# A change to a kernel

A Trainium2 kernel in raw Bass. Each change is traced through the code before it is run; then its result is given, and at the end why.

## The inputs

From the reference program:

~~~python
kernel_name = 'mk_macaron_d1_jaxref_r4_64ac9c'
~~~

The reference program's inputs, by name, type and shape:

~~~text
L0_attn_x: float32 [8, 512, 512]
L0_attn_Wq: float32 [512, 512]
L0_attn_Wk: float32 [512, 512]
L0_attn_Wv: float32 [512, 512]
L0_attn_Wo: float32 [512, 512]
L0_ffn_w_gate_up: float32 [4096, 512]
L0_ffn_w_proj: float32 [512, 2048]
~~~

## The kernel

This version passes the check below. Parts that the changes do not touch are left out, as marked.

~~~python
from contextlib import ExitStack
import math
import concourse.bass as bass
from concourse import mybir
F32 = mybir.dt.float32
F16 = mybir.dt.float16
BF16 = mybir.dt.bfloat16
U32 = mybir.dt.uint32
ALU = mybir.AluOpType
ACT = mybir.ActivationFunctionType
AX = mybir.AxisListType
RMAX = bass.bass_isa.ReduceOp.max
P = 128
HEADS = 32
# ... lines 15 to 21 stand in the diff
    H = w_proj.shape[1]
    KD, KH = D // P, H // P
    DK = D // HEADS
    NB = B * S // P
    BPS = S // P
    CH = 512
    NC = H // CH
    XS_LOG2 = 11
# ... lines 30 to 36 stand in the diff
    VS = VW + 1
    assert D == 512 and H == 2048 and DK == 16 and NC == 4 and BPS == 4
# ... lines 39 to 42 left out
    at_units = [w.rearrange("(t p) d -> p t d", p=P) for w in (Wq, Wk, Wv, Wo)]
    NGU, NWP = 2 * H // 512, D // P
# ... lines 45 to 63 stand in the diff
            return ctx.enter_context(nc.sbuf_tensor(name, shape, dt))
        def psum(name, shape):
# ... lines 66 to 78 stand in the diff
        wat_lo = [sb(f"w{n}_lo", [P, KD, D], F16) for n in "qkvo"]
        Q, K, V, O = range(4)
        stream = sb("stream", [P, RING, D], F32)
        xhat = sb("xhat", [P, D], F32)
        xh = sb("xh", [P, 2, D], F16)
        xt = {s: sb(f"xt_{s}", [P, 2, KD, P], F16) for s in "ABC"}
        hid = sb("hid", [P, 2, CH], F32)
        sq = sb("sq", [P, 2, CH], F32)
        acc = {s: sb(f"acc_{s}", [P, CH], F32) for s in "AC"}
        h_hi = sb("h_hi", [P, 3, CH], F16)
        h_lo = sb("h_lo", [P, 3, CH], F16)
        q4 = sb("q4", [P, 2, HEADS, 4, DK], F16)
        k4 = sb("k4", [P, HEADS, 4, DK], F16)
# ... lines 92 to 99 stand in the diff
        ot = sb("ot", [P, 2, KD, P], F16)
        masked = sb("masked", [P, 2, 4, 2 * P], F32)
        id32 = sb("id32", [P, P], F32)
        idb = sb("idb", [P, P], BF16)
        mask = sb("mask", [P, 2 * P], F32)
        ones = sb("ones", [P, 1], F32)
# ... lines 106 to 111 stand in the diff
        var_eps = {s: sb(f"var_eps_{s}", [P, 1], F32) for s in "ABC"}
        rstd = {s: sb(f"rstd_{s}", [P, 1], F32) for s in "ABC"}
        sq_mean = {s: sb(f"sq_mean_{s}", [P, 1], F32) for s in "AC"}
# ... lines 115 to 117 left out
        w_floor = sb("w_floor", [P, 4], F32)
        w_pow2 = sb("w_pow2", [P, 4], F32)
# ... lines 120 to 125 stand in the diff
        gu_unit_max = sb("gu_unit_max", [P, 2, NC], F32)
        gu_absmax = sb("gu_absmax", [P, 2], F32)
# ... lines 128 to 130 left out
        h_scale = sb("h_scale", [P, 1], F32)
        h_scale_u = sb("h_scale_u", [P, 1], F32)
# ... lines 133 to 139 stand in the diff
        w_keep = kt_flat[:, 3 * 2048:4 * 2048].bitcast(BF16)
# ... lines 141 to 151 stand in the diff
        w_in = [sem(f"w_in{n}") for n in (0, 1)]
        w_mag = sem("w_mag")
# ... lines 154 to 169 left out
        sc_step = sem("sc_step")
# ... lines 171 to 173 left out
        p_up = {s: sem(f"p_up_{s}") for s in "AC"}
# ... lines 175 to 181 stand in the diff
        a_tanh = {s: sem(f"a_tanh_{s}") for s in "AC"}
# ... lines 183 to 189 stand in the diff
        d_gate = {s: sem(f"d_gate_{s}") for s in "AC"}
        d_h = {s: sem(f"d_h_{s}") for s in "AC"}
# ... lines 192 to 198 stand in the diff
        d_on = sem("d_on")
        d_x1, d_x2, d_x3 = sem("d_x1"), sem("d_x2"), sem("d_x3")
# ... lines 201 to 205 left out
        g_rms = {s: sem(f"g_rms_{s}") for s in "AC"}
# ... lines 207 to 218 stand in the diff
                eng.wait_ge(s, n)
        def block_at(step, offset):
            b, rest = divmod(step - offset, 8)
            return b if rest == 0 and 0 <= b < NB else None
        def group_at(step, offset):
            n = step - offset
            return (n // 8, n % 8) if 0 <= n < 8 * NB else (None, None)
        def groups_by(step, offset):
            return min(max(step - offset + 1, 0), 8 * NB)
# ... lines 228 to 246 left out
        def split_free(eng, step, s):
# ... lines 248 to 253 left out
            eng.wait_ge(t_x["A"], 16)
        def xhat_free(eng, step):
# ... lines 256 to 261 left out
            eng.wait_ge(d_xl["A"], 1)
        def slot(b):
            return stream[:, b % RING, :]
# ... lines 265 to 270 left out
        def flat(ap):
# ... lines 272 to 279 stand in the diff
            def load_x(b):
                rows = slice(b * P, (b + 1) * P)
                sp.dma_start(slot(b), xf[rows, :]).then_inc(x_in[b % 2], 16)
            def transpose(dst, src, done):
                sp.dma_start_transpose(dst, src).then_inc(done, 16)
            def normalised_t(s, b, consumed, n):
                sp.wait_ge(d_xl[s], b + 1)
                need(sp, consumed, n)
                transpose(xt[s][:, :, :, :].rearrange("p a b c -> p (a b) c"), flat(xh[:, :, :]), t_x[s])
            load_x(0)
            for n, u in enumerate(UNITS):
# ... lines 291 to 294 left out
                if u < NGU:
                    sp.dma_start(w_raw[n % 2].rearrange("p (t d) -> p t d", t=4), gu_units[u]).then_inc(w_in[n % 2], 16)
                else:
                    sp.dma_start(w_raw[n % 2], wp_units[u - NGU]).then_inc(w_in[n % 2], 16)
            sp.wait_ge(w_parts, NTU)
            sp.dma_start(at_raw[Q], at_units[Q]).then_inc(a_in[Q], 16)
            sp.dma_start(at_raw[K], at_units[K]).then_inc(a_in[K], 16)
            for n in (0, 1):
                sp.wait_ge(w_q[n], NTU // 2)
            sp.dma_start(at_raw[V], at_units[V]).then_inc(a_in[V], 16)
            sp.dma_start(at_raw[O], at_units[O]).then_inc(a_in[O], 16)
            for b in (2, 3):
                sp.wait_ge(x_in[b % 2], 16)
                load_x(b)
            for step in range(STEPS + 1):
                b = block_at(step, Q_AT + 1)
# ... lines 311 to 317 stand in the diff
                    sp.wait_ge(a_k, b + 1)
# ... lines 319 to 331 stand in the diff
                b = block_at(step, SPLIT_C)
                if b is not None:
                    normalised_t("C", b, p_up["C"], 8 * b)
                b = block_at(step, SPLIT_A)
                if b is not None and b > 0:
                    normalised_t("A", b, p_up["A"], 8 * b)
                b = block_at(step, SPLIT_O)
                if b is not None:
                    sp.wait_ge(d_ol, b + 1)
# ... lines 341 to 343 left out
                if b is not None:
                    sp.wait_ge(d_x3, b + 1)
                    sp.dma_start(of[b * P:(b + 1) * P, :], slot(b)).then_inc(x_out, 16)
                b = block_at(step, LN_A - 8)
                if b is not None and b >= 4:
                    if b < RING:
                        sp.wait_ge(a_tr, 2)
                    else:
                        sp.wait_ge(x_out, 16 * (b - RING + 1))
                    sp.wait_ge(x_in[b % 2], 16 * (b // 2))
                    load_x(b)
            sp.wait_ge(x_out, 16 * NB)
        @block.gpsimd
        def _(pool):
            pool.memset(id32[:, :], 0.0).then_inc(consts, 1)
            pool.memset(mask[:, :], 0.0).then_inc(consts, 1)
            pool.memset(ones[:, :], 1.0).then_inc(consts, 1)
            pool.memset(neg_half[:, :], -0.5).then_inc(consts, 1)
            pool.memset(prob_bias[:, :], PROB_LOG2 * math.log(2.0)).then_inc(consts, 1)
            pool.wait_ge(consts, 5)
            pool.affine_select(out=id32[:, :], in_=id32[:, :], compare_op=ALU.not_equal, fill=1.0, base=0,
                               pattern=[[-1, P]], channel_multiplier=1).then_inc(consts, 1)
            pool.affine_select(out=mask[:, 0:P], in_=mask[:, 0:P], compare_op=ALU.is_ge, fill=NEG, base=0,
                               pattern=[[1, P]], channel_multiplier=-1).then_inc(consts, 1)
            pool.affine_select(out=mask[:, P:2 * P], in_=mask[:, P:2 * P], compare_op=ALU.is_ge, fill=NEG, base=0,
                               pattern=[[-1, P]], channel_multiplier=1).then_inc(consts, 1)
# ... lines 370 to 373 left out
            power(rstd["A"], var_eps["A"], d_ve["A"], g_rstd["A"], 0)
            pool.wait_ge(w_gmax, NGU + 1)
            pool.partition_all_reduce(gu_max[:, :], gu_absmax[:, :], P, RMAX).then_inc(w_gall, 1)
            def step_of(step):
                if step == 0:
                    for n in (0, 1):
# ... lines 380 to 387 stand in the diff
                if step == 6:
                    pool.wait_ge(d_h["A"], 2 * NC)
                    pool.memset(v[:, :, :, 2 * DK:VS], 1.0).then_inc(g_fill, 1)
                b = block_at(step, ADD_A)
                if b is not None:
                    power(rms_inv["A"], sq_mean["A"], d_sqm["A"], g_rms["A"], b)
                b = block_at(step, ADD_C)
                if b is not None:
                    power(rms_inv["C"], sq_mean["C"], d_sqm["C"], g_rms["C"], b)
# ... lines 397 to 406 left out
                if s and c > 0:
                    pool.wait_ge(a_sq[s], 4 * bf + c + 1)
                    need(pool, g_acc[s], 3 * bf + c - 1)
                    pool.tensor_tensor(out=acc[s][:, :], in0=acc[s][:, :], in1=sq[:, step % 2, :],
                                       op=ALU.add).then_inc(g_acc[s], 1)
                if s and c == 3:
                    pool.wait_ge(g_acc[s], 3 * bf + 3)
                    pool.tensor_tensor(out=acc[s][:, 0:256], in0=acc[s][:, 0:256], in1=acc[s][:, 256:512],
                                       op=ALU.add).then_inc(g_fold[s], 1)
# ... lines 416 to 430 stand in the diff
        def _(act):
            def copy(dst, src, ready, n, done, scale=1.0):
                act.wait_ge(ready, n)
                act.activation(dst, src, ACT.Copy, scale=scale).then_inc(done, 1)
            def tanh_half(s, b, c, step):
                act.wait_ge(p_up[s], 8 * b + 2 * c + 1)
                act.activation(hid[:, step % 2, :], ps_g[:, :], ACT.Tanh,
                               scale=0.5 * 2.0 ** -XS_LOG2).then_inc(a_tanh[s], 1)
# ... lines 439 to 444 left out
            def spread(n):
                act.wait_ge(w_grp, n + 1)
                need(act, w_dif, n)
                act.activation(w_wide.rearrange("p (g k) -> p g k", g=G64),
                               grp_scale[:, n % 2, :].unsqueeze(2).to_broadcast([P, G64, 64]),
                               ACT.Copy).then_inc(w_spread, 1)
            def store(n):
# ... lines 452 to 456 left out
                for half in (0, 1):
                    t = act.activation(dst[:, k * half:k * half + k, :],
                                       ps_w[n % 2][half].bitcast(BF16).rearrange("p (a b) -> p a b", a=k), ACT.Copy)
                t.then_inc(w_st, 1)
# ... lines 461 to 468 stand in the diff
            for n in range(NTU + 2):
# ... lines 470 to 477 left out
                if early_chunk(n - 2, 0) is not None:
                    c = early_chunk(n - 2, 0)
                    tanh_half("A", 0, c, c)
            def step_of(step):
                if weight_half(step, 1) is not None:
# ... lines 483 to 505 stand in the diff
                        split_free(act, step, s)
                        copy(xh[:, 0, :], xhat[:, :], d_xh[s], b + 1, a_xh[s])
                b = block_at(step, SPLIT_O)
# ... lines 509 to 530 stand in the diff
                    if sb_:
                        need(act, p_dn[sb_], 4 * bb + cb + 1)
                    copy(h_hi[:, step % 3, :], hid[:, step % 2, :], d_h[s],
                         4 * bf + c + 1 + (NC if s == "A" else 0), a_hh[s])
# ... lines 535 to 537 left out
                    if c > 0 and sa:
# ... lines 539 to 549 stand in the diff
        def _(dve):
            dve.wait_ge(consts, NCONST)
            dve.tensor_copy(idb[:, :], id32[:, :]).then_inc(ids, 1)
            def scales(n):
# ... lines 554 to 558 left out
                dve.tensor_scalar(grp_scale[:, n % 2, :], grp_sum[:, n % 2, :], 1.0 / 64, CLIP_MIN,
                                  ALU.mult, ALU.max).then_inc(w_grp, 1)
# ... lines 561 to 567 left out
            def quantise(n):
# ... lines 569 to 571 left out
                dve.tensor_tensor(out=diff, in0=w_wide, in1=w, op=ALU.subtract).then_inc(w_dif, 1)
# ... lines 573 to 577 left out
                dve.tensor_tensor(out=diff, in0=diff, in1=w_keep, op=ALU.mult).then_inc(w_step, 1)
# ... lines 579 to 581 left out
                dve.tensor_tensor(out=w_tern[n % 2], in0=diff, in1=w_sign[n % 3], op=ALU.mult).then_inc(w_q[n % 2], 1)
            def hidden_scale():
# ... lines 584 to 587 left out
                dve.tensor_scalar(gu_prod[:, :], gu_pow2[:, 0:1], gu_pow2[:, 1:2], 2.0 ** 6, ALU.mult,
                                  ALU.mult).then_inc(fs_step, 1)
# ... lines 590 to 592 left out
                dve.tensor_scalar(h_scale_u[:, :], h_scale[:, :], 0.5 * 2.0 ** (-2 * XS_LOG2), None,
                                  ALU.mult).then_inc(fs_step, 1)
                dve.tensor_tensor(out=h_scale2[:, :], in0=h_scale[:, :], in1=h_scale[:, :],
                                  op=ALU.mult).then_inc(fs_step, 1)
                dve.wait_ge(fs_step, 5)
                dve.tensor_scalar(rms_eps[:, :], h_scale2[:, :], 4.0 * RMS_EPS, None, ALU.mult).then_inc(fs_step, 1)
# ... lines 599 to 603 left out
            def attention_scales():
                dve.wait_ge(a_all, 1)
                dve.tensor_scalar(w_floor[:, :], w_max[:, :], 2.0 ** -40, None, ALU.max).then_inc(sc_step, 1)
                dve.wait_ge(sc_step, 1)
                dve.tensor_scalar(w_pow2[:, :].bitcast(U32), w_floor[:, :].bitcast(U32), 0x7F800000, None,
                                  ALU.bitwise_and).then_inc(sc_step, 1)
                dve.wait_ge(sc_step, 2)
                dve.reciprocal(w_rec[:, :], w_pow2[:, :]).then_inc(sc_step, 1)
                dve.wait_ge(sc_step, 3)
                dve.tensor_scalar(w_scale[:, :], w_rec[:, :], 2.0 ** WS_LOG2, None, ALU.mult).then_inc(sc_step, 1)
# ... lines 614 to 626 stand in the diff
                dve.wait_ge(ready, n)
                dve.bn_stats(st6[s][:, :], slot(b)).then_inc(d_st[s], 1)
# ... lines 629 to 631 left out
                dve.tensor_scalar(var_eps[s][:, :], mean_var[s][:, 1:2], LN_EPS, 2.0 ** (-2 * XS_LOG2), ALU.add,
                                  ALU.mult).then_inc(d_ve[s], 1)
            def norm_apply(s, b):
                dve.wait_ge(g_rstd[s], b + 1)
                dve.tensor_scalar(xhat[:, :], slot(b), mean_var[s][:, 0:1], rstd[s][:, 0:1],
                                  ALU.subtract, ALU.mult).then_inc(d_xh[s], 1)
            def take_lo(dst, src, hi, ready, n, done):
                dve.wait_ge(ready, n)
                dve.tensor_tensor(out=dst, in0=src, in1=hi, op=ALU.subtract).then_inc(done, 1)
            def take_scaled_lo(dst, src, hi, ready, n, done, scale):
                dve.wait_ge(ready, n)
                dve.scalar_tensor_tensor(out=dst, in0=src, scalar=scale, in1=hi, op0=ALU.mult,
                                         op1=ALU.subtract).then_inc(done, 1)
            def gated(s, b, c, step):
                dve.wait_ge(a_tanh[s], 4 * b + c + 1)
                dve.scalar_tensor_tensor(out=hid[:, step % 2, :], in0=hid[:, step % 2, :], scalar=1.0,
                                         in1=ps_g[:, :], op0=ALU.add, op1=ALU.mult).then_inc(d_gate[s], 1)
            def hidden(s, b, c, dst, step, scale):
                dve.wait_ge(d_gate[s], 4 * b + c + 1)
                dve.wait_ge(p_up[s], 8 * b + 2 * c + 2)
# ... lines 652 to 677 stand in the diff
                parts = o[:, :, 0:2 * DK].rearrange("p h (t d) -> p h d t", t=2)
                dve.tensor_reduce(o_sum[:, :, :], parts, AX.X, ALU.add).then_inc(d_osum, 1)
                dve.reciprocal(row_inv[:, :].unsqueeze(2), o[:, :, 2 * DK:VW]).then_inc(d_rinv, 1)
# ... lines 681 to 683 left out
                dve.tensor_tensor(out=head_view(o_norm[:, ct * P:(ct + 1) * P]), in0=o_sum[:, :, :],
                                  in1=row_inv[:, :].unsqueeze(2).to_broadcast([P, 8, DK]),
# ... lines 686 to 692 stand in the diff
                dve.wait_ge(g_rms[s], b + 1)
                dve.scalar_tensor_tensor(out=slot(b), in0=ps_y[:, :], scalar=rms_inv[s][:, 0:1], in1=slot(b),
                                         op0=ALU.mult, op1=ALU.add).then_inc(done, 1)
            norm_stats("A", 0, x_in[0], 16)
            norm_apply("A", 0)
            take_lo(xh[:, 1, :], xhat[:, :], xh[:, 0, :], a_xh["A"], 1, d_xl["A"])
# ... lines 699 to 709 left out
            def step_of(step):
# ... lines 711 to 714 left out
                b = block_at(step, SQ_C + 1)
                if b is not None:
                    square_mean("C", b)
                b = block_at(step, SQ_A + 1)
                if b is not None:
                    square_mean("A", b)
# ... lines 721 to 740 stand in the diff
                        take_lo(xh[:, 1, :], xhat[:, :], xh[:, 0, :], a_xh[s], b + 1, d_xl[s])
# ... lines 742 to 748 stand in the diff
                    add_ffn("A", b, d_x1)
                b = block_at(step, ADD_C)
                if b is not None:
                    add_ffn("C", b, d_x3)
                b, g = group_at(step, NORM)
                if b is not None and g % 2:
                    normalise_o(b, g // 2)
                b = block_at(step, SPLIT_O)
# ... lines 757 to 759 left out
                first = s == "A" and bf == 0
                if s and not first:
                    gated(s, bf, c, step)
                if s:
# ... lines 764 to 767 left out
                    if first:
                        dve.tensor_scalar(hid[:, step % 2, :], h_first[:, c, :], h_scale[:, 0:1], None,
                                          ALU.mult).then_inc(d_h["A"], 1)
                    else:
                        hidden(s, bf, c, hid[:, step % 2, :], step, h_scale_u[:, 0:1])
# ... lines 773 to 782 stand in the diff
                b = block_at(step, LN_B)
# ... lines 784 to 789 left out
                b = block_at(step, LN_C)
# ... lines 791 to 806 left out
        def _(pe):
            pe.wait_ge(ids, 1)
            def up(s, c, half, bank):
                for j in range(4):
                    at = half * H + (4 * c + j) * P
# ... lines 812 to 816 left out
            def attention_weight(n):
# ... lines 818 to 821 left out
                for k in range(2):
                    for a in range(4):
                        row = (n % 2 * 2 + k) * P
                        t = pe.transpose(ps_s[:, k * CH + a * P:k * CH + (a + 1) * P], at_raw[m][:, a, row:row + P],
# ... lines 826 to 860 stand in the diff
                    for j in range(4):
                        t = pe.matmul(ps_y[:, :], part[:, (step - 1) % 3, j * P:(j + 1) * P], wp_t[:, 4 * c + j, :],
                                      start=(c == 0 and j == 0 and part is h_hi), stop=(c == 3 and j == 3 and part is h_lo))
                t.then_inc(p_dn[s], 1)
            def prob_v(b, g):
                place = b % BPS
                for pair in range(2):
                    for o in range(2):
                        hd = 4 * g + 2 * pair + o
# ... lines 870 to 876 stand in the diff
                if early_chunk(n, 1) is not None:
                    c = early_chunk(n, 1)
                    pe.wait_ge(w_st, 2 * c + 2)
                    need(pe, d_h["A"], c)
                    if c == 0:
                        pe.wait_ge(t_x["A"], 16)
                    up("A", c, 0, ps_g)
                    up("A", c, 1, ps_u)
                pe.wait_ge(w_q[n % 2], n // 2 + 1)
                need(pe, w_st, n - 1)
                for a in range(4):
                    for k in range(4):
# ... lines 889 to 891 left out
                        t = pe.transpose(bank[:, tile % 8 * P:tile % 8 * P + P], w_tern[n % 2][:, src:src + P],
# ... lines 893 to 895 left out
            def step_of(step):
                b, g = group_at(step, SCORES)
# ... lines 898 to 905 stand in the diff
                    scores(b, g)
                s, b, c = ffn_at(step)
                sb_, bb, cb = ffn_before(step)
                first = s == "A" and b == 0
                if s and not first:
                    if c == 0:
                        pe.wait_ge(t_x[s], 16 * (b + 1))
                    if sb_ == "A" and bb == 0:
                        pe.wait_ge(d_h["A"], NC)
                    else:
                        pe.wait_ge(d_gate[sb_], 4 * bb + cb + 1)
                    up(s, c, 0, ps_g)
# ... lines 918 to 930 stand in the diff
                        if s == "A":
                            need(pe, d_x3, min(max((step - ADD_C) // 8 + 1, 0), NB))
                            need(pe, d_x1, b)
                        else:
                            need(pe, d_x1, min((step - ADD_A) // 8 + 1, NB))
                            need(pe, d_x3, b)
# ... lines 937 to 943 stand in the diff
                        need(pe, d_on, 4 * b + g // 2)
# ... lines 945 to 963 stand in the diff
                        pe.wait_ge(a_lo, 2)
                    project(Q, xt["B"], p_q)
                b = block_at(step, K_AT)
                if b is not None:
                    pe.wait_ge(a_q, b + 1)
# ... lines 969 to 971 left out
                    project(K, xt["B"], p_k)
                b = block_at(step, V_AT)
                if b is not None:
                    pe.wait_ge(a_k, b + 1)
                    pe.wait_ge(d_k, b + 1)
                    if b == 0:
                        pe.wait_ge(a_lo, 6)
                    project(V, xt["B"], p_v)
# ... lines 980 to 986 stand in the diff
                    attention_weight(weight_half(step, 0))
# ... lines 988 to 1005 left out
~~~

## The check

Each version is built for the chip and then run in the instruction-level simulator with its race detector on. The run must end, and the outputs must be finite and agree with the reference within bounds. A version can fail by a data race, a semaphore race, a deadlock, NaN or inf, wrong values, a read of memory that it has not written, or a refusal by the build. The simulator fills memory that was never written with NaN and refuses most reads of bytes that still belong to an earlier tile.

## Change 1, to the kernel above

~~~diff
--- before.py
+++ after.py
@@ -15,7 +15,7 @@
 LN_EPS = 1e-5
 RMS_EPS = 2.0 ** -23
 CLIP_MIN = 1.0011717677116394e-08
-NEG = -3.0e38
+NEG = -2.0 ** 100
 PROB_LOG2 = 15
 def macaron(nc, x, Wq, Wk, Wv, Wo, w_gate_up, w_proj, out):
     B, S, D = x.shape
@@ -30,7 +30,6 @@
     WS_LOG2 = 13
     QK_LOG2 = 21
     V_LOG2 = 19
-    M_LOG2 = 15
     RING = 8
     QRING = 3
     VW = 2 * DK + 1
@@ -45,19 +44,17 @@
     NTU = NGU + NWP
     G64 = 32
     UNITS = [u for c in range(NC) for u in (c, NC + c)] + list(range(NGU, NTU))
-    LN_A, XHAT_A, SPLIT_A = -6, -4, -3
+    LN_A, XHAT_A, SPLIT_A = -5, -4, -2
     UP_A, SQ_A, ADD_A = 0, 4, 5
     LN_B, XHAT_B, SPLIT_B = 5, 6, 7
-    Q_AT, K_AT, V_AT = 8, 9, 12
+    Q_AT, K_AT, V_AT = 8, 9, 11
     SCORES = 12
-    M_AT = SCORES + 7
-    SCORES_T = 20
-    PROB = SCORES_T + 1
-    PV = SCORES_T + 2
+    PROB = SCORES + 1
+    PV = SCORES + 2
     NORM = PV + 1
-    SPLIT_O, WO_AT = NORM + 7, 31
-    LN_C, XHAT_C, SPLIT_C = 32, 33, 34
-    UP_C, SQ_C, ADD_C = 36, 40, 41
+    SPLIT_O, WO_AT = NORM + 7, 23
+    LN_C, XHAT_C, SPLIT_C = 24, 25, 26
+    UP_C, SQ_C, ADD_C = 28, 32, 33
     STEPS = 8 * (NB - 1) + ADD_C + 1
     with ExitStack() as ctx:
         def sb(name, shape, dt):
@@ -66,13 +63,13 @@
             return ctx.enter_context(nc.psum_tensor(name, shape, F32))
         def sem(name):
             return ctx.enter_context(nc.semaphore(name))
-        ps_s = psum("ps_s", [P, 1024])
+        ps_s = psum("ps_s", [P, 2 * CH])
         ps_g = psum("ps_g", [P, CH])
         ps_u = psum("ps_u", [P, CH])
         ps_y = psum("ps_y", [P, CH])
         ps_o = psum("ps_o", [P, CH])
-        ps_m0 = psum("ps_m0", [P, CH])
-        ps_m1 = psum("ps_m1", [P, CH])
+        ps_m = psum("ps_m", [P, CH])
+        ps_q = psum("ps_q", [P, CH])
         wgu_t = sb("wgu_t", [P, KD, 2 * H], BF16)
         wp_t = sb("wp_t", [P, KH, D], BF16)
         wat_hi = [sb(f"w{n}_hi", [P, KD, D], F16) for n in "qkvo"]
@@ -92,8 +89,8 @@
         qt = sb("qt", [P, QRING, HEADS // 2, P], F16)
         kt = sb("kt", [P, HEADS // 2, BPS, P], F16)
         v = sb("v", [P, BPS, HEADS, VS], F16)
-        prob = sb("prob", [P, 2, 8, P], F32)
-        pt = sb("pt", [P, 2, 2, 8, P], F16)
+        prob = sb("prob", [P, 2, 2, 2, 4, P], F16)
+        pt = sb("pt", [P, 2, 2, 2, 4, P], F16)
         o_sum = sb("o_sum", [P, 8, DK], F32)
         o_norm = sb("o_norm", [P, D], F32)
         oh = sb("oh", [P, 2, D], F16)
@@ -106,6 +103,7 @@
         neg_half = sb("neg_half", [P, 1], F32)
         prob_bias = sb("prob_bias", [P, 1], F32)
         row_max = sb("row_max", [P, HEADS], F32)
+        exp_bias = sb("exp_bias", [P, HEADS], F32)
         row_inv = sb("row_inv", [P, 8], F32)
         st6 = {s: sb(f"st6_{s}", [P, 6], F32) for s in "ABC"}
         mean_var = {s: sb(f"mean_var_{s}", [P, 2], F32) for s in "ABC"}
@@ -120,6 +118,7 @@
         w_rec = sb("w_rec", [P, 4], F32)
         w_scale = sb("w_scale", [P, 4], F32)
         out_scale = sb("out_scale", [P, 1], F32)
+        exp_scale = sb("exp_scale", [P, 1], F32)
         neg_exp_scale = sb("neg_exp_scale", [P, 1], F32)
         grp_sum = sb("grp_sum", [P, 2, G64], F32)
         grp_scale = sb("grp_scale", [P, 2, G64], BF16)
@@ -133,7 +132,7 @@
         h_scale2 = sb("h_scale2", [P, 1], F32)
         rms_eps = sb("rms_eps", [P, 1], F32)
         kt_flat = kt[:, :, :, :].rearrange("p a b c -> p (a b c)")
-        prob_flat = prob[:, :, :, :].rearrange("p a b c -> p (a b c)")
+        prob_flat = prob[:, :, :, :, :, :].rearrange("p a b c d e -> p (a b c d e)").bitcast(F32)
         v_flat = v[:, :, :, :].rearrange("p a b c -> p (a b c)")
         w_raw = [stream[:, 4:8, :].rearrange("p a b -> p (a b)"), prob_flat]
         w_abs = [kt_flat[:, 2048 * n:2048 * n + 2048].bitcast(BF16) for n in range(3)]
@@ -141,11 +140,12 @@
         w_wide = k4[:, :, :, :].rearrange("p a b c -> p (a b c)").bitcast(BF16)
         w_sign = [qt[:, n, :, :].rearrange("p a b -> p (a b)").bitcast(BF16) for n in range(3)]
         w_diff = [q4[:, n, :, :, :].rearrange("p a b c -> p (a b c)").bitcast(BF16) for n in range(2)]
-        w_tern = [pt[:, n, :, :, :].rearrange("p a b c -> p (a b c)").bitcast(BF16) for n in range(2)]
+        w_tern = [pt[:, n, :, :, :, :].rearrange("p a b c d -> p (a b c d)").bitcast(BF16) for n in range(2)]
         at_raw = [stream[:, 4:8, :], prob_flat.rearrange("p (t d) -> p t d", t=4),
                   kt_flat[:, 0:4096].bitcast(F32).rearrange("p (t d) -> p t d", t=4),
                   kt_flat[:, 4096:8192].bitcast(F32).rearrange("p (t d) -> p t d", t=4)]
         h_first = v_flat[:, 0:4096].bitcast(F32).rearrange("p (c d) -> p c d", c=NC)
+        ps_sq = ps_q[:, 0:1]
         ps_w = [(ps_s[:, 0:CH], ps_s[:, CH:2 * CH]), (ps_y[:, :], ps_o[:, :])]
         consts = sem("consts")
         ids = sem("ids")
@@ -175,7 +175,7 @@
         p_dn = {s: sem(f"p_dn_{s}") for s in "AC"}
         p_sq = {s: sem(f"p_sq_{s}") for s in "AC"}
         p_q, p_k, p_v = sem("p_q"), sem("p_k"), sem("p_v")
-        p_s, p_st = sem("p_s"), sem("p_st")
+        p_s = sem("p_s")
         p_pv = sem("p_pv")
         p_wo = sem("p_wo")
         a_xh = {s: sem(f"a_xh_{s}") for s in "ABC"}
@@ -183,7 +183,7 @@
         a_hh = {s: sem(f"a_hh_{s}") for s in "AC"}
         a_sq = {s: sem(f"a_sq_{s}") for s in "AC"}
         a_q, a_k, a_v = sem("a_q"), sem("a_k"), sem("a_v")
-        a_neg, a_exp = sem("a_neg"), sem("a_exp")
+        a_bias, a_exp = sem("a_bias"), sem("a_exp")
         a_ph = sem("a_ph")
         a_oh = sem("a_oh")
         d_xl = {s: sem(f"d_xl_{s}") for s in "ABC"}
@@ -192,7 +192,6 @@
         d_sqm = {s: sem(f"d_sqm_{s}") for s in "AC"}
         d_q, d_k, d_v = sem("d_q"), sem("d_k"), sem("d_v")
         d_mx = sem("d_mx")
-        d_mh, d_m = sem("d_mh"), sem("d_m")
         d_pl = sem("d_pl")
         d_ol = sem("d_ol")
         d_osum, d_rinv = sem("d_osum"), sem("d_rinv")
@@ -207,12 +206,11 @@
         d_hl = {s: sem(f"d_hl_{s}") for s in "AC"}
         g_acc = {s: sem(f"g_acc_{s}") for s in "AC"}
         g_fold = {s: sem(f"g_fold_{s}") for s in "AC"}
-        g_mask0, g_mask = sem("g_mask0"), sem("g_mask")
         g_fill = sem("g_fill")
         x_in = [sem(f"x_in{n}") for n in (0, 1)]
         x_out = sem("x_out")
         t_x = {s: sem(f"t_x_{s}") for s in "ABC"}
-        t_q, t_qm, t_k, t_o = sem("t_q"), sem("t_qm"), sem("t_k"), sem("t_o")
+        t_q, t_k, t_p, t_o = sem("t_q"), sem("t_k"), sem("t_p"), sem("t_o")
         NCONST = 8
         def need(eng, s, n):
             if n > 0:
@@ -272,8 +270,12 @@
             return ap.rearrange("p a b -> p (a b)")
         def head_view(ap):
             return ap.rearrange("p (h d) -> p h d", d=DK)
-        def halves(tiles, b):
-            return tiles if b % BPS else tiles.rearrange("p (j h) q -> p j h q", h=2)[:, :, 1, :]
+        def first_half(b):
+            return 0 if b % BPS else 1
+        def prob_part(ap, b):
+            return ap[:, first_half(b):2, :, :]
+        def prob_f32(b, g):
+            return masked[:, g % 2, :, :].rearrange("p h (t k) -> p t h k", t=2)[:, first_half(b):2, :, :]
         block = ctx.enter_context(nc.Block())
         @block.sync
         def _(sp):
@@ -311,7 +313,7 @@
                 if b is not None:
                     sp.wait_ge(a_q, b + 1)
                     sp.wait_ge(d_q, b + 1)
-                    need(sp, p_st, 8 * (b - QRING + 1))
+                    need(sp, p_s, 16 * (b - QRING + 1))
                     transpose(qt[:, b % QRING, :, :], q4[:, b % 2, :, :, :].rearrange("p a b c -> p (a b c)"), t_q)
                 b = block_at(step, K_AT + 1)
                 if b is not None:
@@ -319,13 +321,15 @@
                     sp.wait_ge(d_k, b + 1)
                     if b == 0:
                         sp.wait_ge(a_tr, 8)
-                    need(sp, p_st, 8 * (b - 2))
+                    need(sp, p_s, 16 * (b - 2))
                     transpose(kt[:, :, b % BPS, :], k4[:, :, :, :].rearrange("p a b c -> p (a b c)"), t_k)
-                b = block_at(step, M_AT)
-                if b is not None:
-                    sp.wait_ge(d_m, b + 1)
-                    sp.wait_ge(p_s, 8 * b + 8)
-                    transpose(qt[:, b % QRING, :, :], q4[:, b % 2, :, :, :].rearrange("p a b c -> p (a b c)"), t_qm)
+                b, g = group_at(step, PROB)
+                if b is not None:
+                    sp.wait_ge(d_pl, 8 * b + g + 1)
+                    need(sp, p_pv, 8 * b + g - 1)
+                    first = first_half(b)
+                    transpose(pt[:, g % 2, first:2, :, :, :].rearrange("p a b c d -> p (a b c) d"),
+                              prob[:, g % 2, first:2, :, :, :].rearrange("p a b c d -> p (a b c d)"), t_p)
                 b = block_at(step, SPLIT_B)
                 if b is not None:
                     normalised_t("B", b, p_v, b)
@@ -380,8 +384,6 @@
                         pool.wait_ge(w_q[n], NTU // 2)
                     pool.memset(q4[:, :, :, 3, :], 0.0).then_inc(g_fill, 1)
                     pool.memset(k4[:, :, 3, :], 0.0).then_inc(g_fill, 1)
-                    pool.wait_ge(g_fill, 2)
-                    pool.memset(k4[:, :, 3, 0:2], 2.0 ** M_LOG2).then_inc(g_fill, 1)
                 if step == 2:
                     pool.wait_ge(a_mx, 4)
                     pool.partition_all_reduce(w_max[:, :], w_absmax[:, :], P, RMAX).then_inc(a_all, 1)
@@ -416,15 +418,6 @@
                     pool.wait_ge(g_fold[s], 2 * bf + 1)
                     pool.tensor_tensor(out=acc[s][:, 0:P], in0=acc[s][:, 0:P], in1=acc[s][:, P:2 * P],
                                        op=ALU.add).then_inc(g_fold[s], 1)
-                b, g = group_at(step, SCORES_T)
-                if b is not None:
-                    p4 = prob[:, g % 2, :, :].rearrange("p (j h) q -> p j h q", h=2)
-                    pool.wait_ge(a_exp, 8 * b + g + 1)
-                    if b % BPS:
-                        pool.affine_select(out=p4[:, :, 0, :], in_=p4[:, :, 0, :], compare_op=ALU.is_ge, fill=0.0,
-                                           base=0, pattern=[[0, 4], [-1, P]], channel_multiplier=1).then_inc(g_mask0, 1)
-                    pool.affine_select(out=p4[:, :, 1, :], in_=p4[:, :, 1, :], compare_op=ALU.is_ge, fill=0.0,
-                                       base=0, pattern=[[0, 4], [1, P]], channel_multiplier=-1).then_inc(g_mask, 1)
             for step in range(STEPS):
                 step_of(step)
         @block.scalar
@@ -461,8 +454,8 @@
             def attention_weight(n):
                 m, k = n // 2, slice(n % 2 * 2, n % 2 * 2 + 2)
                 act.wait_ge(a_tr, n + 1)
-                act.wait_ge(sc_step, 6)
-                act.activation(wat_hi[m][:, k, :], ps_s[:, :].rearrange("p (k d) -> p k d", k=2), ACT.Copy,
+                act.wait_ge(sc_step, 7)
+                act.activation(wat_hi[m][:, k, :], ps_s[:, 0:2 * CH].rearrange("p (k d) -> p k d", k=2), ACT.Copy,
                                scale=w_scale[:, m:m + 1]).then_inc(a_hi, 1)
             copy(xh[:, 0, :], xhat[:, :], d_xh["A"], 1, a_xh["A"])
             magnitudes(0)
@@ -483,23 +476,28 @@
                     attention_weight(weight_half(step, 1))
                 b = block_at(step, Q_AT + 1)
                 if b is not None:
-                    need(act, t_qm, 16 * (b - 1))
+                    need(act, t_q, 16 * (b - 1))
+                    if b == 0:
+                        act.wait_ge(g_fill, 2)
+                    copy(q4[:, b % 2, :, 0:3:2, :],
+                         head_view(ps_m[:, :]).unsqueeze(2).to_broadcast([P, HEADS, 2, DK]), p_q, b + 1, a_q,
+                         2.0 ** -QK_LOG2)
+                b = block_at(step, K_AT + 1)
+                if b is not None:
+                    need(act, t_k, 16 * b)
+                    copy(k4[:, :, 0:2, :], head_view(ps_m[:, :]).unsqueeze(2).to_broadcast([P, HEADS, 2, DK]),
+                         p_k, b + 1, a_k, 2.0 ** -QK_LOG2)
+                b = block_at(step, V_AT + 1)
+                if b is not None:
+                    need(act, p_pv, 8 * (b - 2))
                     if b == 0:
                         act.wait_ge(g_fill, 3)
-                    copy(q4[:, b % 2, :, 0:3:2, :],
-                         head_view(ps_m1[:, :]).unsqueeze(2).to_broadcast([P, HEADS, 2, DK]), p_q, b + 1, a_q,
-                         2.0 ** -QK_LOG2)
-                b = block_at(step, K_AT + 1)
-                if b is not None:
-                    need(act, t_k, 16 * b)
-                    copy(k4[:, :, 0:2, :], head_view(ps_m1[:, :]).unsqueeze(2).to_broadcast([P, HEADS, 2, DK]),
-                         p_k, b + 1, a_k, 2.0 ** -QK_LOG2)
-                b = block_at(step, V_AT + 1)
-                if b is not None:
-                    need(act, p_pv, 8 * (b - 2))
-                    if b == 0:
-                        act.wait_ge(g_fill, 4)
-                    copy(v[:, b % BPS, :, 0:DK], head_view(ps_m1[:, :]), p_v, b + 1, a_v, 2.0 ** -V_LOG2)
+                    copy(v[:, b % BPS, :, 0:DK], head_view(ps_m[:, :]), p_v, b + 1, a_v, 2.0 ** -V_LOG2)
+                b, g = group_at(step, PROB)
+                if b is not None:
+                    act.wait_ge(a_exp, 8 * b + g + 1)
+                    need(act, t_p, 16 * (8 * b + g - 1))
+                    act.activation(prob_part(prob[:, g % 2, :, 0, :, :], b), prob_f32(b, g), ACT.Copy).then_inc(a_ph, 1)
                 for s, offset in SPLITS:
                     b = block_at(step, offset)
                     if b is not None and (s != "A" or b > 0):
@@ -509,22 +507,21 @@
                 if b is not None:
                     need(act, t_o, 16 * b)
                     copy(oh[:, 0, :], o_norm[:, :], d_on, 4 * b + 4, a_oh)
-                b, g = group_at(step, PROB)
-                if b is not None:
-                    act.wait_ge(g_mask, 8 * b + g + 1)
-                    need(act, p_pv, 8 * b + g - 1)
-                    act.activation(halves(pt[:, 0, g % 2, :, :], b), halves(prob[:, g % 2, :, :], b),
-                                   ACT.Copy).then_inc(a_ph, 1)
+                b, g = group_at(step, SCORES)
+                if b is not None:
+                    act.wait_ge(d_mx, 16 * b + 2 * g + 2)
+                    need(act, a_exp, 8 * (b - 1) + g + 1)
+                    act.activation(exp_bias[:, 4 * g:4 * g + 4], row_max[:, 4 * g:4 * g + 4], ACT.Identity,
+                                   bias=prob_bias[:, 0:1], scale=neg_exp_scale[:, 0:1]).then_inc(a_bias, 1)
+                    act.wait_ge(a_bias, 8 * b + g + 1)
+                    for h in range(4):
+                        p = masked[:, g % 2, h, P * first_half(b):2 * P]
+                        t = act.activation(p, p, ACT.Exp, bias=exp_bias[:, 4 * g + h:4 * g + h + 1],
+                                           scale=exp_scale[:, 0:1])
+                    t.then_inc(a_exp, 1)
                 s, b, c = ffn_at(step)
                 if s and not (s == "A" and b == 0):
                     tanh_half(s, b, c, step)
-                b, g = group_at(step, SCORES_T)
-                if b is not None:
-                    act.wait_ge(p_st, 8 * b + g + 1)
-                    need(act, d_pl, 8 * b + g - 1)
-                    act.activation(halves(prob[:, g % 2, :, :], b),
-                                   halves(ps_s[:, :].rearrange("p (t q) -> p t q", q=P), b), ACT.Relu,
-                                   scale=neg_exp_scale[:, 0:1]).then_inc(a_neg, 1)
                 s, bf, c = ffn_at(step)
                 if s:
                     sb_, bb, cb = ffn_before(step - 2)
@@ -539,11 +536,6 @@
                         act.wait_ge(g_acc[sa], 3 * ba + ca)
                     squares = acc[s][:, :] if c == 0 else sq[:, step % 2, :]
                     act.activation(squares, hid[:, step % 2, :], ACT.Square).then_inc(a_sq[s], 1)
-                b, g = group_at(step, SCORES_T)
-                if b is not None:
-                    act.wait_ge(a_neg, 8 * b + g + 1)
-                    p = halves(prob[:, g % 2, :, :], b)
-                    act.activation(p, p, ACT.Exp, bias=prob_bias[:, 0:1], scale=-1.0).then_inc(a_exp, 1)
             for step in range(STEPS):
                 step_of(step)
         @block.vector
@@ -614,13 +606,16 @@
                 dve.tensor_scalar(neg_exp_scale[:, :], w_pow2[:, Q:Q + 1], w_pow2[:, K:K + 1],
                                   -2.0 ** (2 * (QK_LOG2 - XS_LOG2 - WS_LOG2)) / math.sqrt(DK),
                                   ALU.mult, ALU.mult).then_inc(sc_step, 1)
+                dve.tensor_scalar(exp_scale[:, :], w_pow2[:, Q:Q + 1], w_pow2[:, K:K + 1],
+                                  2.0 ** (2 * (QK_LOG2 - XS_LOG2 - WS_LOG2)) / math.sqrt(DK),
+                                  ALU.mult, ALU.mult).then_inc(sc_step, 1)
                 dve.tensor_scalar(out_scale[:, :], w_pow2[:, V:V + 1], w_pow2[:, O:O + 1],
                                   2.0 ** (V_LOG2 - XS_LOG2 - 2 * WS_LOG2), ALU.mult, ALU.mult).then_inc(sc_step, 1)
-                dve.wait_ge(sc_step, 6)
+                dve.wait_ge(sc_step, 7)
             def attention_weight(n):
                 m, k = n // 2, slice(n % 2 * 2, n % 2 * 2 + 2)
                 dve.wait_ge(a_hi, n + 1)
-                dve.scalar_tensor_tensor(out=wat_lo[m][:, k, :], in0=ps_s[:, :].rearrange("p (k d) -> p k d", k=2),
+                dve.scalar_tensor_tensor(out=wat_lo[m][:, k, :], in0=ps_s[:, 0:2 * CH].rearrange("p (k d) -> p k d", k=2),
                                          scalar=w_scale[:, m:m + 1], in1=wat_hi[m][:, k, :], op0=ALU.mult,
                                          op1=ALU.subtract).then_inc(a_lo, 1)
             def norm_stats(s, b, ready, n):
@@ -652,26 +647,18 @@
                 dve.scalar_tensor_tensor(out=dst, in0=ps_u[:, :], scalar=scale, in1=hid[:, step % 2, :],
                                          op0=ALU.mult, op1=ALU.mult).then_inc(d_h[s], 1)
             def masked_max(b, g):
-                dve.wait_ge(p_s, 8 * b + g + 1)
-                need(dve, d_mx, 8 * b + g - 1)
-                need(dve, d_m, b)
+                need(dve, d_pl, 8 * b + g - 1)
+                need(dve, a_bias, 8 * (b - 1) + g + 1)
                 first = 0 if b % BPS else P
-                for pair in range(2):
-                    for o in range(2):
+                for o in range(2):
+                    dve.wait_ge(p_s, 16 * b + 2 * g + o + 1)
+                    for pair in range(2):
                         hd = 4 * g + 2 * pair + o
-                        at = o * CH + pair * 2 * P
-                        m = dve.tensor_tensor_reduce(masked[:, g % 2, 2 * pair + o, first:2 * P], ps_s[:, at + first:at + 2 * P],
+                        m = dve.tensor_tensor_reduce(masked[:, g % 2, 2 * pair + o, first:2 * P],
+                                                     ps_s[:, o * CH + pair * 2 * P + first:o * CH + (pair + 1) * 2 * P],
                                                      mask[:, first:2 * P], 1.0, NEG, ALU.add, ALU.max,
                                                      row_max[:, hd:hd + 1])
-                m.then_inc(d_mx, 1)
-            def max_rows(b):
-                m = row_max[:, :].unsqueeze(2)
-                dve.wait_ge(d_mx, 8 * b + 8)
-                dve.wait_ge(t_q, 16 * (b + 1))
-                dve.tensor_scalar(q4[:, b % 2, :, 3, 0:1], m, -2.0 ** -M_LOG2, None, ALU.mult).then_inc(d_mh, 1)
-                dve.wait_ge(d_mh, b + 1)
-                dve.scalar_tensor_tensor(out=q4[:, b % 2, :, 3, 1:2], in0=m, scalar=-2.0 ** -M_LOG2,
-                                         in1=q4[:, b % 2, :, 3, 0:1], op0=ALU.mult, op1=ALU.subtract).then_inc(d_m, 1)
+                    m.then_inc(d_mx, 1)
             def normalise_o(b, ct):
                 dve.wait_ge(p_pv, 8 * b + 2 * ct + 2)
                 o = ps_o[:, 0:8 * VW].rearrange("p (h t) -> p h t", h=8)
@@ -686,7 +673,7 @@
                                   op=ALU.mult).then_inc(d_on, 1)
             def square_mean(s, b):
                 dve.wait_ge(p_sq[s], b + 1)
-                dve.tensor_scalar(sq_mean[s][:, :], ps_m0[:, 0:1], 4.0 / H, rms_eps[:, 0:1], ALU.mult,
+                dve.tensor_scalar(sq_mean[s][:, :], ps_sq, 4.0 / H, rms_eps[:, 0:1], ALU.mult,
                                   ALU.add).then_inc(d_sqm[s], 1)
             def add_ffn(s, b, done):
                 dve.wait_ge(p_dn[s], 4 * b + 4)
@@ -721,20 +708,22 @@
                 b, g = group_at(step, SCORES)
                 if b is not None:
                     masked_max(b, g)
-                    if g == 7:
-                        max_rows(b)
                 b = block_at(step, Q_AT + 1)
                 if b is not None:
-                    take_scaled_lo(q4[:, b % 2, :, 1, :], head_view(ps_m1[:, :]), q4[:, b % 2, :, 0, :], a_q, b + 1,
+                    take_scaled_lo(q4[:, b % 2, :, 1, :], head_view(ps_m[:, :]), q4[:, b % 2, :, 0, :], a_q, b + 1,
                                    d_q, 2.0 ** -QK_LOG2)
                 b = block_at(step, K_AT + 1)
                 if b is not None:
-                    take_scaled_lo(k4[:, :, 2, :], head_view(ps_m1[:, :]), k4[:, :, 0, :], a_k, b + 1, d_k,
+                    take_scaled_lo(k4[:, :, 2, :], head_view(ps_m[:, :]), k4[:, :, 0, :], a_k, b + 1, d_k,
                                    2.0 ** -QK_LOG2)
                 b = block_at(step, V_AT + 1)
                 if b is not None:
-                    take_scaled_lo(v[:, b % BPS, :, DK:2 * DK], head_view(ps_m1[:, :]), v[:, b % BPS, :, 0:DK],
+                    take_scaled_lo(v[:, b % BPS, :, DK:2 * DK], head_view(ps_m[:, :]), v[:, b % BPS, :, 0:DK],
                                    a_v, b + 1, d_v, 2.0 ** -V_LOG2)
+                b, g = group_at(step, PROB)
+                if b is not None:
+                    take_lo(prob_part(prob[:, g % 2, :, 1, :, :], b), prob_f32(b, g),
+                            prob_part(prob[:, g % 2, :, 0, :, :], b), a_ph, 8 * b + g + 1, d_pl)
                 for s, offset in SPLITS:
                     b = block_at(step, offset)
                     if b is not None and (s != "A" or b > 0):
@@ -742,7 +731,7 @@
                 b = block_at(step, WO_AT + 1)
                 if b is not None:
                     dve.wait_ge(p_wo, b + 1)
-                    dve.scalar_tensor_tensor(out=slot(b), in0=ps_m1[:, :], scalar=out_scale[:, 0:1], in1=slot(b),
+                    dve.scalar_tensor_tensor(out=slot(b), in0=ps_m[:, :], scalar=out_scale[:, 0:1], in1=slot(b),
                                              op0=ALU.mult, op1=ALU.add).then_inc(d_x2, 1)
                 b = block_at(step, ADD_A)
                 if b is not None:
@@ -773,10 +762,6 @@
                 if step in (0, 1):
                     for m in ((Q, K), (V, O))[step]:
                         largest(m)
-                b, g = group_at(step, PROB)
-                if b is not None:
-                    take_lo(halves(pt[:, 1, g % 2, :, :], b), halves(prob[:, g % 2, :, :], b),
-                            halves(pt[:, 0, g % 2, :, :], b), a_ph, 8 * b + g + 1, d_pl)
                 if s:
                     take_lo(h_lo[:, step % 3, :], hid[:, step % 2, :], h_hi[:, step % 3, :], a_hh[s], 4 * bf + c + 1,
                             d_hl[s])
@@ -826,35 +811,27 @@
                                          id32[:, :])
                 t.then_inc(a_tr, 1)
             def square_sum(s):
-                t = pe.matmul(ps_m0[:, 0:1], acc[s][:, 0:P], ones[:, :], start=True, stop=True)
+                t = pe.matmul(ps_sq, acc[s][:, 0:P], ones[:, :], start=True, stop=True)
                 t.then_inc(p_sq[s], 1)
             def project(m, tokens, done):
                 for k in range(KD):
                     for n, (part, w) in enumerate(((0, wat_hi), (0, wat_lo), (1, wat_hi))):
-                        t = pe.matmul(ps_m1[:, :], tokens[:, part, k, :], w[m][:, k, :], start=(k == 0 and n == 0),
+                        t = pe.matmul(ps_m[:, :], tokens[:, part, k, :], w[m][:, k, :], start=(k == 0 and n == 0),
                                       stop=(k == KD - 1 and n == 2))
                 t.then_inc(done, 1)
             def scores(b, g):
                 place = b % BPS
+                keys = slice(place - 1, place + 1) if place else slice(0, 1)
                 for pair in range(2):
                     for o in range(2):
+                        rows = slice(64 * o, 64 * o + 3 * DK)
                         at = o * CH + pair * 2 * P
-                        rows = slice(64 * o, 64 * o + 3 * DK)
-                        keys = slice(place - 1, place + 1) if place else slice(0, 1)
-                        t = pe.matmul(ps_s[:, at + (0 if place else P):at + 2 * P], qt[rows, b % QRING, 2 * g + pair, :],
+                        t = pe.matmul(ps_s[:, at + P * first_half(b):at + 2 * P],
+                                      qt[rows, b % QRING, 2 * g + pair, :],
                                       kt[rows, 2 * g + pair, keys, :].rearrange("p a b -> p (a b)"),
                                       start=True, stop=True)
-                t.then_inc(p_s, 1)
-            def scores_t(b, g):
-                place = b % BPS
-                for pair in range(2):
-                    for half in ((0, 1) if place else (1,)):
-                        for o in range(2):
-                            at = o * CH + pair * 2 * P + half * P
-                            rows = slice(64 * o, 64 * o + 64)
-                            t = pe.matmul(ps_s[:, at:at + P], kt[rows, 2 * g + pair, place - 1 + half, :],
-                                          qt[rows, b % QRING, 2 * g + pair, :], start=True, stop=True)
-                t.then_inc(p_st, 1)
+                        if pair:
+                            t.then_inc(p_s, 1)
             def down(s, b, c, step):
                 for part, ready in ((h_hi, a_hh[s]), (h_lo, d_hl[s])):
                     pe.wait_ge(ready, 4 * b + c + 1)
@@ -870,7 +847,7 @@
                         at = hd % 8 * VW
                         products = [(half, part) for half in ((0, 1) if place else (1,)) for part in (0, 1)]
                         for n, (half, part) in enumerate(products):
-                            t = pe.matmul(ps_o[:, at:at + VW], pt[:, part, g % 2, (o * 2 + pair) * 2 + half, :],
+                            t = pe.matmul(ps_o[:, at:at + VW], pt[:, g % 2, half, part, 2 * pair + o, :],
                                           v[:, place - 1 + half, hd, 0:VW], start=(n == 0), stop=(n == len(products) - 1))
                 t.then_inc(p_pv, 1)
             for n, u in enumerate(UNITS):
@@ -898,8 +875,7 @@
                 if b is not None:
                     if step == SCORES:
                         pe.wait_ge(a_lo, 8)
-                    need(pe, a_neg, groups_by(step - 1, SCORES_T))
-                    need(pe, d_mx, groups_by(step - 1, SCORES))
+                    need(pe, d_mx, 2 * groups_by(step - 1, SCORES))
                     if g == 0:
                         pe.wait_ge(t_q, 16 * (b + 1))
                         pe.wait_ge(t_k, 16 * (b + 1))
@@ -918,13 +894,6 @@
                 if s and not first:
                     pe.wait_ge(d_h[sb_], 4 * bb + cb + 1 + (NC if sb_ == "A" and bb > 0 else 0))
                     up(s, c, 1, ps_u)
-                b, g = group_at(step, SCORES_T)
-                if b is not None:
-                    need(pe, d_mx, groups_by(step, SCORES))
-                    need(pe, a_neg, groups_by(step - 1, SCORES_T))
-                    if g == 0:
-                        pe.wait_ge(t_qm, 16 * (b + 1))
-                    scores_t(b, g)
                 s, b, c = ffn_at(step - 1)
                 if s:
                     if c == 0:
@@ -937,7 +906,7 @@
                     down(s, b, c, step)
                 b, g = group_at(step, PV)
                 if b is not None:
-                    pe.wait_ge(d_pl, 8 * b + g + 1)
+                    pe.wait_ge(t_p, 16 * (8 * b + g + 1))
                     if g == 0:
                         pe.wait_ge(d_v, b + 1)
                     if g % 2 == 0:
@@ -945,19 +914,19 @@
                     prob_v(b, g)
                 b = block_at(step, SQ_C)
                 if b is not None:
-                    need(pe, d_sqm["A"], min(b + 5, NB))
+                    need(pe, d_sqm["A"], min(b + 4, NB))
                     pe.wait_ge(g_fold["C"], 2 * b + 2)
                     square_sum("C")
                 b = block_at(step, SQ_A)
                 if b is not None:
-                    need(pe, d_sqm["C"], b - 4)
+                    need(pe, d_sqm["C"], b - 3)
                     need(pe, d_sqm["A"], b)
                     pe.wait_ge(g_fold["A"], 2 * b + 2)
                     square_sum("A")
                 b = block_at(step, Q_AT)
                 if b is not None:
                     pe.wait_ge(t_x["B"], 16 * (b + 1))
-                    need(pe, d_x2, b - 2)
+                    need(pe, d_x2, b - 1)
                     need(pe, d_v, b)
                     if b == 0:
                         pe.wait_ge(a_hi, 2)
@@ -980,7 +949,7 @@
                 b = block_at(step, WO_AT)
                 if b is not None:
                     pe.wait_ge(t_o, 16 * (b + 1))
-                    need(pe, d_v, min(b + 3, NB))
+                    need(pe, d_v, min(b + 2, NB))
                     need(pe, d_x2, b)
                     project(O, ot, p_wo)
                 if weight_half(step, 0) is not None:
~~~

### Trace

1. The diff in order.
- `NEG` becomes `-2.0 ** 100`, `M_LOG2` goes, and the step offsets move: LN_A -5, SPLIT_A -2, V_AT 11, PROB 13, PV 14, WO_AT 23, LN_C 24, UP_C 28, SQ_C 32.
- PSUM: `ps_m0`/`ps_m1` become `ps_m` and `ps_q`, with `ps_sq` in `ps_q`.
- `prob` and `pt` become fp16 [P,2,2,2,4,P]; `exp_bias` and `exp_scale` are new.
- Semaphores: `p_st`, `a_neg`, `d_mh`, `d_m`, `g_mask0`, `g_mask`, `t_qm` go; `a_bias` and `t_p` are new.
- SP: the M_AT transpose goes and a `prob` to `pt` transpose per group arrives.
- Pool: the 2^M_LOG2 memset and the probability masks go.
- ACT: exp runs in place on `masked`, then a copy writes `prob` part 0.
- DVE: `masked_max` increments `d_mx` twice per group, `take_lo` fills `prob` part 1, `sc_step` ends at 7.
- PE: `scores` increments `p_s` twice per group, `scores_t` goes, PV waits on `t_p`, and the `d_sqm`, `d_x2`, `d_v` counts change.

2. Space. `ps_s` takes two banks; g, u, y, o, m and q take six, which makes eight. `prob` holds 4096 fp16 elements, 8 KiB per partition, as 2048 fp32 did. `prob_flat` as fp32 is 2048 wide and `w_tern` 2*2*4*128 = 2048, so the aliases keep their sizes. `exp_bias` adds 128 bytes.

3. Fill counts. `g_fill` counts the q4 memset, the k4 memset and the v memset: 1, 2, 3. ACT waits for 2 before q4 and 3 before v. Rows 48 to 63 of each head are no longer read by `rows = slice(64 * o, 64 * o + 3 * DK)`. The lost 2^15 fill served only the removed max rows.

4. Does DVE read a bank that PE still writes? PE order is pair 0 (o=0, o=1), then pair 1 (o=0, inc; o=1, inc). At `p_s` = 16b+2g+1 both bank-0 products are complete, since the Trainium skill's page on TensorE says matmuls complete in program order. The product still running targets bank 1, and DVE reads offset 0 to 511. The next group waits for `2 * groups_by(step - 1, SCORES)`, 2 after the first group. No collision here.

5. Values. `scores` puts queries on partitions and keys on the free axis, so `row_max` is per query. The bias is -scale*max + 15 ln 2, so the largest probability is near 2^15, inside fp16. A masked entry is near -2^100 times `exp_scale`; even with a scale of 2^-30, exp gives 0. The diagonal is never masked. Finite and sound.

6. Reuse of `masked[g%2]`, `row_max`, `exp_bias`. With m = 8b+g, `need(dve, d_pl, 8 * b + g - 1)` means groups up to m-2 are split, and that split followed ACT's copy through `a_ph`. `row_max` of block b-1 is protected by `need(dve, a_bias, 8 * (b - 1) + g + 1)`, and exp_bias by `a_exp`. ACT waits on its own `a_bias` and `a_exp` between dependent instructions. All ordered.

7. Bank `ps_m`. Q at 8b+8 follows WO of block b-2 at 8b+7: `need(pe, d_x2, b - 1)` counts blocks 0 to b-2. WO at 8b+23 follows V of block b+1 at 8b+19: count b+2. `ps_sq`: C at 8b+32 follows A of block b+3 at 8b+28, count b+4; A at 8b+4 follows C of block b-4 at 8b, count b-3. Each matches the diff.

8. Layout. `prob_f32` gives [P, halves, 4, P], as does `prob_part(prob[:, g % 2, :, 0, :, :], b)`. The transpose takes [P, 16*128], or 8*128 for a first block, into [P, 16, P]. PV reads `pt[:, g % 2, half, part, 2 * pair + o, :]`, the same order. Only SP transposes, so there is one crossbar stream.

9. Can two transposes that raise `t_p` be in flight together? Transpose m waits for `d_pl` >= m+1 and `p_pv` >= m-1. The second says PV of groups 0 to m-2 has run; it says nothing of transpose m-1. Take m = 1: `d_pl` >= 2, and `need(sp, p_pv, 0)` emits no wait. Transpose 1 may be issued while transpose 0 runs.

10. Does the `d_pl` chain bring in transpose m-1? `take_lo` m follows ACT's copy m, which has `need(act, t_p, 16 * (8 * b + g - 1))`, that is 16(m-1): transposes 0 to m-2. For m = 1 that is 0. DVE at step 13+m also runs `masked_max` of group m+1 first, which needs PE's scores at step 13+m. PE issues those before PV of m-1 in the same step; its latest earlier PV, at step 12+m, is group m-2. So this chain also stops at m-2. `prob` and `pt` alternate on g%2, so the data needs no more than that, and no printed line makes SP wait for its own `t_p`.

11. Consequence for the waits. PV of group 0 waits for `t_p` >= 16. Transposes 0 and 1 each add 16 increments, and either can supply some. The Trainium skill's DMA page says completion is not FIFO per issuing engine and that two DMAs in flight on one semaphore let a wait pass before the first has landed. At m = 9 PV of group 8 waits for 144 while transpose 9 may be adding to it. ACT's wait 16(m-1) is exposed likewise, with m-2 and m-1 both in flight. Only the last transpose has no successor.

12. Contrast with the other DMA semaphores. `x_in` is split by parity, and `sp.wait_ge(x_in[b % 2], 16 * (b // 2))` precedes each later load, though the slots differ; `w_in` is split as well. For `t_q`, PE's scores of block b-1 at 8b+4 wait for 16b before Q of block b at 8b+8 feeds the next transpose. `t_p` has neither the parity nor the chain.

13. Deadlock. ACT at step 13 needs `a_exp` from step 12; DVE at step 13 needs `d_pl` only from group -1; SP's transpose 0 needs `d_pl` 1. PE at step 14 needs `t_p` 16. No cycle. Lines in `xhat_free`, `split_free` and `weight_half` are left out and are not guessed at.

14. Weighing. Arithmetic, banks, layouts and counts close. The single `t_p` with up to two transposes in flight is open on every group pair, starting at groups 0 and 1. It is a wait that different increments can meet, so the race detector is expected to flag a semaphore race. The remaining doubt is whether the detector treats transposes of one queue as ordered.

Verdict before the run: it fails with a semaphore race (chance of passing: 30 in 100).

### Result

The version failed with a semaphore race.

~~~text
SemaphoreRace: SP (I-104) increments semaphore 210:t_p from 16 to 32 and is not ordered after PE (I-16913)'s wait for it >= 16, which can be met by SP (I-102) (incremented it to 16) and also by this update: on hardware the wait may pass after either.
~~~

## Trying a fix

Steps 9 to 11 found this fault. `SP (I-102)` is transpose 0, which raises `t_p` to 16; `SP (I-104)` is transpose 1, which raises it to 32. `PE (I-16913)` is group 0's wait for 16. SP must let transpose m-1 land before issuing m, which covers the PE and ACT waits.

~~~diff
--- before.py
+++ after.py
@@ -328,4 +328,5 @@
                     sp.wait_ge(d_pl, 8 * b + g + 1)
                     need(sp, p_pv, 8 * b + g - 1)
+                    need(sp, t_p, 16 * (8 * b + g))
                     first = first_half(b)
                     transpose(pt[:, g % 2, first:2, :, :, :].rearrange("p a b c d -> p (a b c) d"),
~~~

Transpose m now follows all 16m earlier increments, so any wait on `t_p` for a smaller or equal count is safe from it. SP waits only for a transpose that it has already issued, so no cycle arises, and no space or count moves. `t_q`, `t_k` and `t_x` are chained through their consumers. The remaining risk is a hidden second fault, likely in the left-out `xhat_free` or `split_free` after the shift of `SPLIT_A`. Chance of passing: 78 in 100.

The patched version passed the check.

The pass confirms that SP's wait for `t_p` at 16m closes the race, and no second fault shows. The patched version was not run on a chip. The line cures the fault rather than quieting the check: transpose m is issued only after transposes 0 to m-1 have landed. It gives up the overlap of transposes m-1 and m, which the alternating buffers allowed. The risk placed in the left-out `xhat_free` and `split_free` was a guess, and it did not come up.

## Why change 1 failed

The deciding rule is in the Trainium skill's DMA page: with two DMAs in flight on one semaphore, early engine completions of the later one can fill the earlier one's count. Before the change these lines had no such semaphore, because ACT and DVE wrote `pt` themselves and PE waited on `d_pl`. A chip could be harmed: PV could read `pt` before its transpose has landed. Harm on a chip: not run.

The trace in hindsight. Steps 9 to 11 decided it, and they hold: the waits of SP and ACT reach back two groups, as the two buffers need, but do not protect the shared count. Step 12's contrast also holds: `x_in` is split by parity, and `t_q` for block b-1 is awaited as 16b at 8b+4, before Q of block b at 8b+8.

The result settles step 14's doubt: the checker does not order two transposes merely because one queue issued them. Step 13 set aside the left-out lines of `xhat_free`, `split_free` and `weight_half`, and the finding does not rest on them.

To carry over. When several DMAs raise one semaphore, check each wait on it: every DMA that the wait does not count must be ordered after that wait, or after the increments that the wait counts. In a double-buffered stream on one semaphore, waits that reach back two DMAs match the reuse of the buffers but leave two DMAs adding to the same count. One semaphore per buffer, or a wait for the previous DMA before each issue, removes that.
